# Earlier prefetch of the x tiles in the sync engine's loop, and a later wait on their arrival in the GpSimd loop

A Trainium2 kernel in raw Bass, reviewed for correctness before it was run.

## The reference

~~~python
import numpy as np
import jax
import jax.numpy as jnp
def _softmax(x, axis=-1):
    return jax.nn.softmax(x, axis=axis)
def _gelu(x):
    return jax.nn.gelu(x, approximate=True)
def _silu(x):
    return jax.nn.silu(x)
def _sigmoid(x):
    return jax.nn.sigmoid(x)
def _layernorm(x, axis=-1, eps=1e-05):
    m = jnp.mean(x, axis=axis, keepdims=True)
    v = jnp.var(x, axis=axis, keepdims=True)
    return (x - m) / jnp.sqrt(v + eps)
def _scatter_add(tgt, idx, src, axis=0):
    return tgt.at[idx].add(src)
def _segment_sum(src, seg, n):
    return jax.ops.segment_sum(src, seg, n)
kernel_name = 'mk_adaln_ffn_d2_seqx_r8_5d6784'
def setup_inputs(seed: int=0):
    np.random.seed(seed)
    _w = jnp.asarray
    def _rec_inputs():
        import jax
        import jax.numpy as jnp
        _rk = jax.random.key(seed)
        x = -0.000125 + 0.9999 * jax.random.normal(jax.random.fold_in(_rk, 1), (128, 32, 512), jnp.float32)
        _lenS = 32 - jax.random.randint(jax.random.fold_in(_rk, 7), (128,), 0, max(1, 32 // 4) + 1, jnp.int32)
        _lenS2 = 32 - jax.random.randint(jax.random.fold_in(_rk, 8), (128,), 0, max(1, 32 // 4) + 1, jnp.int32)
        cond_128 = 0.0061147 + 1.02565 * jax.random.normal(jax.random.fold_in(_rk, 11), (128, 128), jnp.float32)
        fside_S_0 = -0.022604 + 0.987366 * jax.random.normal(jax.random.fold_in(_rk, 12), (32,), jnp.float32)
        return (x, cond_128, fside_S_0)
    x, cond_128, fside_S_0 = _rec_inputs()
    def _L0_cond_setup():
        import jax, jax.numpy as jnp
        import numpy as np
        K = 8
        T = 1.0
        D_EMBD = 128
        IN_C = 32
        OUT_C = 32
        BS = 32
        H = 512
        HID = 128
        key = jax.random.key(seed)
        ks = jax.random.split(key, 10)
        s = lambda fan_in: 1.0 / np.sqrt(fan_in)
        return {'x': jax.random.normal(ks[0], (BS, IN_C, H), dtype=jnp.float32), 'embedding': jax.random.normal(ks[1], (BS, D_EMBD), dtype=jnp.float32), 'W0': jax.random.normal(ks[2], (D_EMBD, HID), dtype=jnp.float32) * s(D_EMBD), 'b0': jnp.zeros((HID,), dtype=jnp.float32), 'W1': jax.random.normal(ks[3], (HID, HID), dtype=jnp.float32) * s(HID), 'b1': jnp.zeros((HID,), dtype=jnp.float32), 'W2': jax.random.normal(ks[4], (HID, K), dtype=jnp.float32) * s(HID), 'b2': jnp.zeros((K,), dtype=jnp.float32), 'weight': jax.random.normal(ks[5], (K, OUT_C, IN_C, 1), dtype=jnp.float32) * s(IN_C), 'bias_k': jax.random.normal(ks[6], (K, OUT_C), dtype=jnp.float32) * 0.1}
    _L0_cond_all = _L0_cond_setup()
    _L0_cond_in = {k: v for k, v in _L0_cond_all.items() if k in ('W0', 'b0', 'W1', 'b1', 'W2', 'b2', 'weight', 'bias_k')}
    del _L0_cond_all
    def _L0_ffn_setup():
        import jax, jax.numpy as jnp
        import numpy as np
        NUM_EXPERTS = 4
        HIDDEN = 512
        RANK = 8
        ALPHA = 8.0
        SCALE = ALPHA / RANK
        key = jax.random.key(seed)
        ks = jax.random.split(key, 6)
        B, T, H, E, R = (4, 512, HIDDEN, NUM_EXPERTS, RANK)
        x = jax.random.normal(ks[0], (B, T, H), dtype=jnp.float32)
        W_up = jax.random.normal(ks[1], (H, H), dtype=jnp.float32) / np.sqrt(H)
        gate_w = jax.random.normal(ks[2], (E, H), dtype=jnp.float32) / np.sqrt(H)
        expert_bias = jnp.zeros((E,), dtype=jnp.float32)
        lora_A = jax.random.normal(ks[3], (E, R, H), dtype=jnp.float32) / np.sqrt(H)
        lora_B = jax.random.normal(ks[4], (E, H, R), dtype=jnp.float32) * 0.01
        return {'x': x, 'W_up': W_up, 'gate_w': gate_w, 'expert_bias': expert_bias, 'lora_A': lora_A, 'lora_B': lora_B}
    _L0_ffn_all = _L0_ffn_setup()
    _L0_ffn_in = {k: v for k, v in _L0_ffn_all.items() if k in ('W_up', 'gate_w', 'expert_bias', 'lora_A', 'lora_B')}
    del _L0_ffn_all
    def _L1_cond_setup():
        import jax, jax.numpy as jnp
        import numpy as np
        from jax import lax
        N, C_IN, L = (32, 32, 512)
        C_OUT, K, GROUPS = (32, 9, 4)
        C_DIM, PAD, STRIDE = (128, 4, 1)
        key = jax.random.key(seed)
        k1, k2, k3, k4, k5 = jax.random.split(key, 5)
        x = jax.random.normal(k1, (N, C_IN, L), dtype=jnp.float32)
        c = jax.random.normal(k2, (N, C_DIM), dtype=jnp.float32)
        weight = jax.random.normal(k3, (C_OUT, C_IN // GROUPS, K), dtype=jnp.float32)
        c_weight = jax.random.normal(k4, (C_OUT, C_DIM), dtype=jnp.float32)
        bias = jax.random.normal(k5, (C_OUT,), dtype=jnp.float32)
        return {'x': x, 'c': c, 'weight': weight, 'c_weight': c_weight, 'bias': bias}
    _L1_cond_all = _L1_cond_setup()
    _L1_cond_in = {k: v for k, v in _L1_cond_all.items() if k in ('weight', 'c_weight')}
    del _L1_cond_all
    def _L1_ffn_setup():
        import jax, jax.numpy as jnp
        import numpy as np
        BATCH, TOK, DIM, OUT = (4, 256, 512, 512)
        E, R, TOP_K = (8, 16, 2)
        SCALING = 16.0 / R
        key = jax.random.key(seed)
        ks = jax.random.split(key, 6)
        return {'x': jax.random.normal(ks[0], (BATCH, TOK, DIM), dtype=jnp.float32), 'W_base': jax.random.normal(ks[1], (OUT, DIM), dtype=jnp.float32) / np.sqrt(DIM), 'b_base': jax.random.normal(ks[2], (OUT,), dtype=jnp.float32) * 0.01, 'W_gate': jax.random.normal(ks[3], (E, DIM), dtype=jnp.float32) * 0.01, 'A': jax.random.normal(ks[4], (E, R, DIM), dtype=jnp.float32) / np.sqrt(DIM), 'B': jax.random.normal(ks[5], (OUT, OUT // OUT * R * 0 + R), dtype=jnp.float32)[None].repeat(E, 0) * 0.0 + jax.random.normal(ks[5], (E, OUT, R), dtype=jnp.float32) * 0.02}
    _L1_ffn_all = _L1_ffn_setup()
    _L1_ffn_in = {k: v for k, v in _L1_ffn_all.items() if k in ('W_base', 'b_base', 'W_gate', 'A', 'B')}
    del _L1_ffn_all
    return {'x': x, 'cond_128': cond_128, 'fside_S_0': fside_S_0, 'L0_cond_W0': _L0_cond_in['W0'], 'L0_cond_b0': _L0_cond_in['b0'], 'L0_cond_W1': _L0_cond_in['W1'], 'L0_cond_b1': _L0_cond_in['b1'], 'L0_cond_W2': _L0_cond_in['W2'], 'L0_cond_b2': _L0_cond_in['b2'], 'L0_cond_weight': _L0_cond_in['weight'], 'L0_cond_bias_k': _L0_cond_in['bias_k'], 'L0_ffn_W_up': _L0_ffn_in['W_up'], 'L0_ffn_gate_w': _L0_ffn_in['gate_w'], 'L0_ffn_expert_bias': _L0_ffn_in['expert_bias'], 'L0_ffn_lora_A': _L0_ffn_in['lora_A'], 'L0_ffn_lora_B': _L0_ffn_in['lora_B'], 'L1_cond_weight': _L1_cond_in['weight'], 'L1_cond_c_weight': _L1_cond_in['c_weight'], 'L1_ffn_W_base': _L1_ffn_in['W_base'], 'L1_ffn_b_base': _L1_ffn_in['b_base'], 'L1_ffn_W_gate': _L1_ffn_in['W_gate'], 'L1_ffn_A': _L1_ffn_in['A'], 'L1_ffn_B': _L1_ffn_in['B']}
def reference(x, cond_128, fside_S_0, L0_cond_W0, L0_cond_b0, L0_cond_W1, L0_cond_b1, L0_cond_W2, L0_cond_b2, L0_cond_weight, L0_cond_bias_k, L0_ffn_W_up, L0_ffn_gate_w, L0_ffn_expert_bias, L0_ffn_lora_A, L0_ffn_lora_B, L1_cond_weight, L1_cond_c_weight, L1_ffn_W_base, L1_ffn_b_base, L1_ffn_W_gate, L1_ffn_A, L1_ffn_B):
    import jax
    import jax.numpy as jnp
    def _L0_cond_ref(x, embedding, W0, b0, W1, b1, W2, b2, weight, bias_k):
        import jax, jax.numpy as jnp
        import numpy as np
        K = 8
        T = 1.0
        D_EMBD = 128
        IN_C = 32
        OUT_C = 32
        BS = 32
        H = 512
        HID = 128
        h = jax.nn.gelu(embedding @ W0 + b0, approximate=False)
        h = jax.nn.gelu(h @ W1 + b1, approximate=False)
        att = jax.nn.softmax((h @ W2 + b2) / T, axis=-1)
        agg_w = jnp.einsum('bk,koi->boi', att, weight[..., 0])
        agg_b = att @ bias_k
        out = jnp.einsum('boi,bih->boh', agg_w, x) + agg_b[:, :, None]
        return out
    def _L0_ffn_ref(x, W_up, gate_w, expert_bias, lora_A, lora_B):
        import jax, jax.numpy as jnp
        import numpy as np
        NUM_EXPERTS = 4
        HIDDEN = 512
        RANK = 8
        ALPHA = 8.0
        SCALE = ALPHA / RANK
        B, T, H = x.shape
        E = gate_w.shape[0]
        x_flat = x.reshape(-1, H)
        logits = x_flat @ gate_w.T + expert_bias
        top1 = jnp.argmax(logits, axis=-1)
        one_hot = jax.nn.one_hot(top1, E, dtype=x_flat.dtype)
        base_out = jnp.einsum('bth,oh->bto', x, W_up)
        z = jnp.einsum('nh,erh->ner', x_flat, lora_A)
        d = jnp.einsum('ner,ehr->neh', z, lora_B) * SCALE
        delta = jnp.einsum('neh,ne->nh', d, one_hot)
        return base_out + delta.reshape(B, T, H)
    def _L1_cond_ref(x, c, weight, c_weight, bias):
        import jax, jax.numpy as jnp
        import numpy as np
        from jax import lax
        N, C_IN, L = (32, 32, 512)
        C_OUT, K, GROUPS = (32, 9, 4)
        C_DIM, PAD, STRIDE = (128, 4, 1)
        out = lax.conv_general_dilated(x, weight, window_strides=(STRIDE,), padding=[(PAD, PAD)], dimension_numbers=('NCH', 'OIH', 'NCH'), feature_group_count=GROUPS)
        ctx = jnp.einsum('nd,od->no', c, c_weight)
        out = out + ctx[:, :, None] + bias[None, :, None]
        return out
    def _L1_ffn_ref(x, W_base, b_base, W_gate, A, B):
        import jax, jax.numpy as jnp
        import numpy as np
        BATCH, TOK, DIM, OUT = (4, 256, 512, 512)
        E, R, TOP_K = (8, 16, 2)
        SCALING = 16.0 / R
        result = jnp.einsum('bnd,od->bno', x, W_base) + b_base
        logits = jnp.einsum('bnd,ed->bne', x, W_gate)
        probs = jax.nn.softmax(logits.astype(jnp.float32), axis=-1)
        top_p, top_i = jax.lax.top_k(probs, TOP_K)
        top_p = top_p / jnp.sum(top_p, axis=-1, keepdims=True)
        top_p = top_p.astype(x.dtype)
        route_w = jnp.sum(jax.nn.one_hot(top_i, E, dtype=x.dtype) * top_p[..., None], axis=-2)
        h = jnp.einsum('bnd,erd->bner', x, A)
        hw = h * route_w[..., None]
        delta = jnp.einsum('bner,eor->bno', hw, B)
        return result + delta * SCALING
    x = x + _L0_ffn_ref(_L0_cond_ref(x, cond_128, L0_cond_W0, L0_cond_b0, L0_cond_W1, L0_cond_b1, L0_cond_W2, L0_cond_b2, L0_cond_weight, L0_cond_bias_k), L0_ffn_W_up, L0_ffn_gate_w, L0_ffn_expert_bias, L0_ffn_lora_A, L0_ffn_lora_B)
    x = x + _L1_ffn_ref(_L1_cond_ref(x, cond_128, L1_cond_weight, L1_cond_c_weight, fside_S_0), L1_ffn_W_base, L1_ffn_b_base, L1_ffn_W_gate, L1_ffn_A, L1_ffn_B)
    return x
_drawn_inputs = setup_inputs
def setup_inputs(seed=0):
    import zlib
    import numpy as np
    out = dict(_drawn_inputs(seed))
    spreads = {'L0_cond_b0': (0.0, 0.8),
     'L0_cond_b1': (0.0, 0.514),
     'L0_cond_b2': (0.0, 0.492),
     'L0_ffn_expert_bias': (0.0, 0.8)}
    factors = {'L0_cond_bias_k': 2.887,
     'L0_ffn_gate_w': 8.0,
     'L0_ffn_lora_A': 8.0,
     'L0_ffn_lora_B': 8.0,
     'L1_ffn_b_base': 64.0}
    for name, (base, spread) in spreads.items():
        noise = np.random.default_rng([zlib.crc32(name.encode()), seed]).standard_normal(out[name].shape)
        drawn = base * np.exp(spread * noise) if base else spread * noise
        out[name] = jnp.asarray(drawn.astype(out[name].dtype))
    for name, factor in factors.items():
        out[name] = (out[name] * factor).astype(out[name].dtype)
    return out
~~~

## The kernel before

This version passed the check below.

Parts that the change does not touch are left out, as marked.

~~~python
from contextlib import ExitStack
import concourse.bass as bass
from concourse import mybir
ALU = mybir.AluOpType
ACT = mybir.ActivationFunctionType
AX_X = mybir.AxisListType.X
F32 = mybir.dt.float32
F32R = mybir.dt.float32r
U32 = mybir.dt.uint32
P = 128
B = 128
C = 32
H = 512
SPT = P // C
NT = B // SPT
NQ = 4
NM = H // NQ
KC = H // P
E0, R0 = 4, 8
Z0 = E0 * R0
E1, R1 = 8, 16
KATT = 8
TAPS = 9
GROUPS = 4
GC = C // GROUPS
NP = 8
NB = H // NP
PADB = NB + 1
GP = 2
CG = C // GP
WIN = 2 * NP
PADT = TAPS + 2 * (NP - 1)
HALF = H // 2
L0W = H + Z0 + E0
L1W = HALF + P + E1
XQ = 16 * SPT
EARLY = 4 * P
SOON = 5
REST = 3
LOWEST = -3.4028234663852886e38
def adaln_ffn(nc, x, cond, fside, W0, b0, W1, b1, W2, b2, wmix, bias_k, w_up, gate_w,
# ... lines 42 to 44 left out
    rows_dram = nc.dram_tensor("agg_rows", [B * C], F32, kind="Internal").ap()
    mix_dram = nc.dram_tensor("agg_mix", [B, C * C], F32, kind="Internal").ap()
    with ExitStack() as ctx:
        def sb(name, shape, dt=F32):
            return ctx.enter_context(nc.sbuf_tensor(name, shape, dt))
        def sem(name):
            return ctx.enter_context(nc.semaphore(name))
        def bank(name, banks=1):
            return ctx.enter_context(nc.psum_tensor(name, [P, banks, 512], F32))
# ... lines 54 to 66 left out
        lane4 = sb("lane4", [P, SPT])
        tile_of = sb("tile_of", [P, NT])
        group_of, parity_of = sb("group_of", [C, GROUPS]), sb("parity_of", [C, GP])
        iota8, iota_e = sb("iota8", [P, E1]), sb("iota_e", [P, E0, R0])
# ... lines 71 to 74 left out
        att, attT = sb("att", [P, KATT]), sb("attT", [KATT, P])
        att_spread = sb("att_spread", [P, NT, KATT])
        agg_b = sb("agg_b", [P, C])
        biasT = sb("biasT", [P, GP, B])
        att_b = sb("att_b", [P, NT, KATT])
        wmix_t = sb("wmix_t", [P, C, KATT])
        rows = sb("rows", [P, B * C])
# ... lines 82 to 97 left out
        wk_s, mix_b = sb("wk_s", [KATT, C * C]), sb("mix_b", [B, C, C])
        mix_all = sb("mix_all", [P, NT, P])
        xtp = sb("xtp", [P, 2, H])
        beat = sb("beat", [P, 1])
# ... lines 102 to 120 left out
        in_small0, in_a1, in_fside, in_gate = sem("in_small0"), sem("in_a1"), sem("in_fside"), sem("in_gate")
        x_in = [sem("x_in0"), sem("x_in1")]
        rows_out, rows_in = sem("rows_out"), [sem("rows_in0"), sem("rows_in_rest")]
        xq_in, stored = [sem("xq_in0"), sem("xq_in1")], [sem("stored0"), sem("stored1")]
# ... lines 125 to 138 left out
                                                          sem("lb_copied"), sem("b1_copied"))
        fill_done, fill_hi, fill_lo = sem("fill_done"), sem("fill_hi"), sem("fill_lo")
        basep_ready, a1p_ready, g1p_ready = sem("basep_ready"), sem("a1p_ready"), sem("g1p_ready")
        prod_done, gsum_done, mixw_done = sem("prod_done"), sem("gsum_done"), sem("mixw_done")
        mix_done, y32_done, yhi_done, ylo_done = sem("mix_done"), sem("y32_done"), sem("yhi_done"), sem("ylo_done")
        up_done, gate0_step, z_ready, zt_done, zT_ready = (sem("up_done"), sem("gate0_step"), sem("z_ready"),
                                                           sem("zt_done"), sem("zT_ready"))
        upgate_done, basegate_done = sem("upgate_done"), sem("basegate_done")
        in_wk, mixb_done, mixb_ready, mixb_out, mix_in = (sem("in_wk"), sem("mixb_done"), sem("mixb_ready"),
                                                          sem("mixb_out"), sem("mix_in"))
        mix_zero, xtp_done = sem("mix_zero"), sem("xtp_done")
        lb_done, x1_done, x1b_done = sem("lb_done"), sem("x1_done"), sem("x1b_done")
        xqhi_done, xqlo_done, ct_done = sem("xqhi_done"), sem("xqlo_done"), sem("ct_done")
        conv_done, c32_done, chi_done, clo_done = sem("conv_done"), sem("c32_done"), sem("chi_done"), sem("clo_done")
        c32b_done = sem("c32b_done")
        base_done, gate1_step, m81_ready, e2_ready, hw_done = (sem("base_done"), sem("gate1_step"), sem("m81_ready"),
                                                               sem("e2_ready"), sem("hw_done"))
        zhi_done, slots_ready = sem("zhi_done"), sem("slots_ready")
        ht_done, hthi_done, htlo_done = sem("ht_done"), sem("hthi_done"), sem("htlo_done")
        delta_done, out_done = sem("delta_done"), sem("out_done")
        fills = []
        def up_columns(w, q):
            return w[:, :, 0:H].rearrange("p k (j q m) -> p q k j m", j=2, q=NQ)[:, q]
        for q in range(NQ):
            fills.append(((in_up[q * 2 // NQ], 32), [wup_raw[:, q, k * P:(k + 1) * P] for k in range(KC)], KC, NM,
                          up_columns(up_hi, q), up_columns(up_lo, q)))
        ga = [ga_raw[:, k * P:(k + 1) * P] for k in range(KC)]
        fills.append(((in_small0, 64), ga, KC, Z0 + E0, up_hi[:, :, H:L0W], up_lo[:, :, H:L0W]))
        LB_FILL = len(fills)
        fills.append(((lb_copied, 1), [lb_rep[:, q].rearrange("m a e r -> m (a e r)")
                                        for q in range(NQ)], NQ, NM, None, None))
        for k in range(KC):
            cols = slice(k * P, (k + 1) * P)
            fills.append(((basep_ready, KC), [base_p[:, dc, cols] for dc in range(KC)], KC, P,
                          base_hi[:, k, :, 0:HALF].rearrange("m j (k d) -> m j k d", k=2),
                          base_lo[:, k, :, 0:HALF].rearrange("m j (k d) -> m j k d", k=2)))
        fills.append(((a1p_ready, 1), [a1_p[:, k * P:(k + 1) * P] for k in range(KC)], KC, P,
                      base_hi[:, :, 0, HALF:HALF + P], base_lo[:, :, 0, HALF:HALF + P]))
        fills.append(((b1_copied, 1), [b1m_t[:, q].rearrange("m e r -> m (e r)") for q in range(NQ)], NQ, NM,
                      b1_hi[:].rearrange("p (m q) -> p q m", q=NQ), b1_lo[:].rearrange("p (m q) -> p q m", q=NQ)))
        fills.append(((g1p_ready, 1), [g1_p[:, k * P:(k + 1) * P] for k in range(KC)], KC, E1,
                      base_hi[:, :, 0, HALF + P:L1W], base_lo[:, :, 0, HALF + P:L1W]))
        NF = len(fills)
        NF1 = LB_FILL + 1
        NF2 = NF1 + KC
        bank_of = [ps_up[:, 0], ps_up[:, 1], ps_base[:, 0], ps_base[:, 1], ps_ct[:, 0], ps_turn[:, 0],
                   ps_base[:, 0], ps_base[:, 1], ps_ct[:, 0], ps_conv[:, 0],
                   ps_base[:, 0], ps_base[:, 1], ps_ct[:, 0]]
        bank_free = [None, None, None, None, (wmix_ready, 1), None,
                     (fill_lo, 3), (fill_lo, 4), (fill_lo, 5), (ctx_ready, 1),
                     (fill_lo, 7), (fill_lo, 8), (fill_lo, 9)]
        assert len(bank_of) == len(bank_free) == NF
        def fill_bank(n, parts=P):
            _, _, cnt, width, hi, _ = fills[n]
            v = bank_of[n][0:parts, 0:cnt * width].rearrange("p (k d) -> p k d", k=cnt)
            if n == LB_FILL or n < NQ:
                v = v.rearrange("p k (j m) -> p k j m", j=2)
            elif len(hi.shape) == 4:
                v = v.rearrange("p (j k) d -> p j k d", j=2)
            return v
        def lora_columns(w):
            return w.rearrange("p (j q m) -> p q j m", j=2, q=NQ)
        def once(tile):
            return not isinstance(tile, int) or 0 <= tile < NT
        def soon(tile):
            return isinstance(tile, int) and tile < SOON
        def after(eng, sem, count):
            if not isinstance(count, int) or count > 0:
                eng.wait_ge(sem, count)
        FIRST, LAST = 4, NT - 2
        STEPS = NT + 2
        def iterate(eng, body):
            for i in range(FIRST):
                body(i, i % 2)
            with eng.Fori(FIRST // 2, LAST // 2) as pair:
                body(pair * 2, 0)
                body(pair * 2 + 1, 1)
            for i in range(LAST, STEPS):
                body(i, i % 2)
        def pair_count(i, par, off):
            return (i + (off - (par + off) % 2)) * 8 + 16
        def chunk_major(c, gp):
            return c[:].rearrange("m k (b g o) -> m g b k o", b=SPT, g=GP)[:, gp]
        def turned(gp):
            return ps_ct[:, 0, gp * HALF:(gp + 1) * HALF].rearrange("m (b k o) -> m b k o", b=SPT, k=KC)
        def conv_columns(w):
            return w[:].rearrange("k g b (p o) -> k (b p) g o", p=NP)
        def conv_turns():
            return ps_mix[:, 0].rearrange("k (s g o) -> k s g o", s=WIN, g=GP)
        def columns_of(x):
            return x.rearrange("p (m j r) -> p j r m", j=2, r=NQ)
        def shifted(j):
            return x1s[:, NQ:NP, 0:NB] if j == 0 else x1s[:, 0:NQ, 1:PADB]
        ps_of = (ps_conv, ps_mix)
        def mix_columns(half):
            return mix_b[:, :, half * C // 2:(half + 1) * C // 2].rearrange("b i o -> b o i")
        def move_x(eng, gp, b):
            eng.dma_start(xq[:, gp, b], x1s[b * C + gp * CG:b * C + (gp + 1) * CG]).then_inc(xq_in[gp], 16)
        block = ctx.enter_context(nc.Block())
        @block.sync
        def _(sp):
            def load_x(t, par):
                sp.dma_start(xt[:, par], x_rows[bass.ds(t * P, P), :]).then_inc(x_in[par], 16)
            def load_base(half):
                k2 = slice(half * KC // 2, (half + 1) * KC // 2)
                sp.dma_start(wbase_raw[:, k2], w_base.rearrange("(k p) h -> p k h", p=P)[:, k2])\
                    .then_inc(in_base[half], 16)
            sp.dma_start(cond_s[:], cond).then_inc(in_cond, 16)
            sp.dma_start(W0_s[:], W0).then_inc(in_mlp[0], 16)
            sp.dma_start(b0_s[:], b0.rearrange("(p a) -> p a", a=1)).then_inc(in_mlp[0], 16)
            sp.dma_start(W1_s[:], W1).then_inc(in_mlp[1], 16)
            sp.dma_start(b1_s[:], b1.rearrange("(p a) -> p a", a=1)).then_inc(in_mlp[1], 16)
            sp.dma_start(W2_s[:], W2).then_inc(in_mlp[2], 16)
            sp.dma_start(b2_s[:], b2.partition_broadcast(P)).then_inc(in_mlp[2], 16)
            sp.dma_start(biask_s[:], bias_k).then_inc(in_bias, 16)
            sp.dma_start(wmix_s[:], wmix.rearrange("k o i a -> o k (i a)")).then_inc(in_mix, 16)
            for half in range(2):
                q2 = slice(half * NQ // 2, (half + 1) * NQ // 2)
                sp.dma_start(wup_raw[0:NB, q2], w_up.rearrange("(m j q) h -> j m q h", j=2, q=NQ)[0, :, q2])\
                    .then_inc(in_up[half], 16)
                if half == 0:
                    load_x(0, 0)
            sp.dma_start(wctx_s[:], wctx).then_inc(in_ctx, 16)
            sp.dma_start(wk_s[:], wmix.rearrange("k o i a -> k (o i a)")).then_inc(in_wk, 16)
            load_base(0)
            sp.wait_ge(aggb_ready, 1)
            sp.dma_start(rows_dram.rearrange("(b o) -> b o", b=B), agg_b[:]).then_inc(rows_out, 16)
            load_base(1)
            sp.wait_ge(rows_out, 16)
            sp.dma_start(rows[:, 0:EARLY], rows_dram[0:EARLY].partition_broadcast(P)).then_inc(rows_in[0], 16)
            load_x(1, 1)
            sp.dma_start(g1_raw[:], w_gate).then_inc(in_gate, 16)
            sp.dma_start(ebias_s[:], ebias.partition_broadcast(P)).then_inc(in_rows, 16)
            for g in range(GP):
                sp.dma_start(fside_s[:, g:g + 1], fside.rearrange("(g o a) -> g o a", g=GP, a=1)[g].unsqueeze(0)
                             .to_broadcast([NP, CG, 1])).then_inc(in_fside, 16)
            sp.dma_start(a1_raw[:], a1.rearrange("e r d -> (e r) d")).then_inc(in_a1, 16)
            sp.dma_start(bbase_s[:], b_base.partition_broadcast(P)).then_inc(in_rows, 16)
            def body(i, par):
                if once(i):
                    sp.wait_ge(x1_done, 2 * (i + 1))
                    for gp in range(GP):
                        for b in range(SPT // 2 + gp):
                            move_x(sp, gp, b)
                    if not isinstance(i, int) or i + 2 < NT:
                        load_x(i + 2, par)
                if isinstance(i, int) and i < REST:
                    part = (B * C - EARLY) // REST
                    cols = slice(EARLY + i * part, B * C if i == REST - 1 else EARLY + (i + 1) * part)
                    sp.dma_start(rows[:, cols], rows_dram[cols].partition_broadcast(P)).then_inc(rows_in[1], 16)
                if isinstance(i, int) and i == 1:
                    sp.wait_ge(mixb_ready, 2)
                    sp.dma_start(mix_dram, mix_b[:].rearrange("b i o -> b (i o)")).then_inc(mixb_out, 16)
                if isinstance(i, int) and i in (2, 3):
                    if i == 2:
                        sp.wait_ge(mixb_out, 16)
                        sp.wait_ge(mix_zero, 1)
                    for s in range((i - 2) * SPT // 2, (i - 1) * SPT // 2):
                        rows_s = slice(s * C, (s + 1) * C)
                        sp.dma_start(mix_all[rows_s, :, rows_s],
                                     mix_dram.rearrange("(t s) (i o) -> s i t o", s=SPT, o=C)[s]).then_inc(mix_in, 16)
                if once(i - 2):
                    sp.wait_ge(out_done, (i - 1) * 2)
                    sp.dma_start(out_rows[bass.ds((i - 2) * P, P), :], ot[:, par]).then_inc(stored[par], 16)
            iterate(sp, body)
            for par in range(2):
                sp.wait_ge(stored[par], 16 * (NT // 2))
        @block.gpsimd
        def _(pool):
            pool.memset(ident[:], 0.0).then_inc(ident_zero, 1)
            pool.wait_ge(ident_zero, 1)
            pool.affine_select(out=ident[:], in_=ident[:], compare_op=ALU.not_equal, fill=1.0, base=0,
                               pattern=[[-1, P]], channel_multiplier=1).then_inc(ident_ready, 1)
            pool.dma_start(ga_raw[0:Z0], lora_a.rearrange("e r h -> (e r) h")).then_inc(in_small0, 16)
            pool.dma_start(ga_raw[Z0:Z0 + E0], gate_w).then_inc(in_small0, 16)
            for j in range(2):
                pool.dma_start(lb_raw[j * NB:(j + 1) * NB].rearrange("m e q r -> m e (q r)"),
                               lora_b.rearrange("e (m j q) r -> j m e (q r)", j=2, q=NQ)[j]).then_inc(in_small0, 16)
            pool.dma_start(wconv_s[:], wconv.rearrange("o i k -> o (i k)")).then_inc(in_conv, 16)
            pool.iota(iota8[:], [[1, E1]], base=0, channel_multiplier=0,
                      allow_small_or_imprecise_dtypes=True).then_inc(consts_ready, 1)
            pool.iota(iota_e[:], [[1, E0], [0, R0]], base=0, channel_multiplier=0,
                      allow_small_or_imprecise_dtypes=True).then_inc(consts_ready, 1)
            pool.memset(x1s[:], 0.0).then_inc(consts_ready, 1)
            pool.memset(mix_all[:], 0.0).then_inc(mix_zero, 1)
            def make_prod(t):
                after(pool, gsum_done, t * 2)
                pool.tensor_tensor(prod[:], wmix_t[:], att_b[:, bass.ds(t, 1), :].to_broadcast([P, C, KATT]),
                                   ALU.mult).then_inc(prod_done, 1)
            def order_x(t, par):
                pool.tensor_copy(xtp[:, par].rearrange("p (j r m) -> p j r m", j=2, r=NQ), columns_of(xt[:, par]))\
                    .then_inc(xtp_done, 1)
            pool.wait_ge(in_small0, 64)
            for n in range(3):
                cp = pool.tensor_copy(lb_rep[:, :, n], lb_raw[:].rearrange("m e q r -> m q e r"))
            cp.then_inc(lb_copied, 1)
            pool.wait_ge(attb_ready, 1)
            pool.wait_ge(wmix_ready, 1)
            make_prod(0)
            make_prod(1)
            pool.dma_start(b1m_raw[:].rearrange("m e q r -> m e (q r)"),
                           bb1.rearrange("e (m q) r -> m e (q r)", q=NQ)).then_inc(in_b1, 16)
            def order_rows(to, w, done):
                for half in range(2):
                    cols = slice(half * HALF, (half + 1) * HALF)
                    cp = pool.tensor_copy(to[:, cols].rearrange("d (a k m) -> d a k m", a=2, k=NQ),
                                          w[:, cols].rearrange("d (m k a) -> d a k m", a=2, k=NQ))
                cp.then_inc(done, 1)
            pool.wait_ge(in_base[0], 16)
            for dc in range(KC // 2):
                order_rows(base_p[:, dc], wbase_raw[:, dc], basep_ready)
            pool.wait_ge(y32_done, 1)
            pool.wait_ge(yhi_done, 1)
            pool.tensor_tensor(y_lo[:], y32[:], y_hi[:], ALU.subtract).then_inc(ylo_done, 1)
            make_prod(2)
            pool.wait_ge(in_base[1], 16)
            for dc in range(KC // 2, KC):
                order_rows(base_p[:, dc], wbase_raw[:, dc], basep_ready)
            pool.wait_ge(in_a1, 16)
            order_rows(a1_p, a1_raw, a1p_ready)
            pool.wait_ge(in_gate, 16)
            order_rows(g1_p, g1_raw, g1p_ready)
            pool.wait_ge(x_in[0], 16)
            order_x(0, 0)
            pool.wait_ge(in_b1, 16)
            pool.tensor_copy(b1m_t[:], b1m_raw[:].rearrange("m e q r -> m q e r")).then_inc(b1_copied, 1)
            def body(i, par):
                if once(i - 1):
                    if once(i + 1):
                        pool.wait_ge(x_in[1 - par], (i + par) * 8 + 16)
                    for gp in range(GP):
                        pool.wait_ge(xqhi_done, 2 * i - 1 + gp)
                        pool.wait_ge(xq_in[gp], i * XQ)
                        pool.tensor_tensor(xq_lo[:, gp], xq[:, gp], xq_hi[:, gp], ALU.subtract)\
                            .then_inc(xqlo_done, 1)
                    if isinstance(i, int) and i == 1:
                        pool.wait_ge(in_rows, 32)
                    pool.wait_ge(x1_done, 2 * i)
                    after(pool, out_done, (i - 2) * 2)
                    for j in range(2):
                        pool.tensor_tensor(columns_of(x1b[:, 1 - par])[:, j], shifted(j), columns_of(bbase_s[:])[:, j],
                                           ALU.add).then_inc(x1b_done, 1)
                if isinstance(i, int) and i + 3 < SOON:
                    make_prod(i + 3)
                if once(i + 1):
                    if not once(i - 1):
                        pool.wait_ge(x_in[1 - par], 16)
                    order_x(i + 1, 1 - par)
                if once(i + 1):
                    pool.wait_ge(y32_done, i + 2)
                    pool.wait_ge(yhi_done, i + 2)
                    pool.tensor_tensor(y_lo[:], y32[:], y_hi[:], ALU.subtract).then_inc(ylo_done, 1)
            iterate(pool, body)
        @block.scalar
        def _(act):
            for half in range(2):
                q2 = slice(half * NQ // 2, (half + 1) * NQ // 2)
                act.dma_start(wup_raw[NB:P, q2], w_up.rearrange("(m j q) h -> j m q h", j=2, q=NQ)[1, :, q2])\
                    .then_inc(in_up[half], 16)
            act.wait_ge(ident_ready, 1)
            act.activation(h1T[:, 0:1], ident[:, 0:1], ACT.Gelu).then_inc(table_loaded, 1)
            act.wait_ge(in_mlp[0], 32)
            act.wait_ge(mlp_done, 1)
            act.wait_ge(table_loaded, 1)
            act.activation(h1T[:], ps_mix[:, 0, 0:P], ACT.Gelu, bias=b0_s[:, 0:1]).then_inc(gelu_done, 1)
            act.wait_ge(in_mlp[1], 32)
            act.wait_ge(mlp_done, 2)
            act.activation(h2T[:], ps_mix[:, 0, 0:P], ACT.Gelu, bias=b1_s[:, 0:1]).then_inc(gelu_done, 1)
            act.activation(ex[:, 0:1], ident[:, 0:1], ACT.Exp).then_inc(table_loaded, 1)
            def high_part(n):
                act.wait_ge(fill_done, n + 1)
                if n == LB_FILL:
                    v = fill_bank(n, 3 * Z0)
                    act.activation(lora_columns(lb_w[0:2 * Z0]), v[0:2 * Z0], ACT.Copy).then_inc(fill_hi, 1)
                    act.activation(lora_columns(lb_tmp[2 * Z0:]), v[2 * Z0:], ACT.Copy).then_inc(fill_hi, 1)
                else:
                    act.activation(fills[n][4], fill_bank(n), ACT.Copy).then_inc(fill_hi, 1)
            def x_high(i, gp):
                act.wait_ge(xq_in[gp], i * XQ)
                after(act, conv_done, 2 * i - 3 + gp)
                act.activation(xq_hi[:, gp], xq[:, gp], ACT.Copy).then_inc(xqhi_done, 1)
            def z_high(t):
                act.wait_ge(zt_done, t + 1)
                act.activation(zT[:], ps_turn[0:3 * Z0, 0, 0:P], ACT.Copy).then_inc(zhi_done, 1)
            def conv_out(t):
                act.wait_ge(conv_done, 2 * t + 1)
                after(act, ct_done, 2 * t - 1)
                for b in range(SPT):
                    cols = slice(b * NB, (b + 1) * NB)
                    act.activation(c32[:, 0, cols], ps_of[0][:, 0, cols], ACT.Identity,
                                   bias=biasT[:, 0, bass.ds(t * SPT + b, 1)]).then_inc(c32_done, 1)
            def y_high(t):
                act.wait_ge(y32_done, t + 1)
                act.activation(y_hi[:], y32[:], ACT.Copy).then_inc(yhi_done, 1)
            act.wait_ge(att_step, 3)
            act.wait_ge(table_loaded, 2)
            act.activation(ex[:], lg[:], ACT.Exp, bias=negm[:, 0:1], accum_out=exsum[:, 0:1]).then_inc(exp_done, 1)
            act.wait_ge(taps_ready, 1)
            act.wait_ge(masks_ready, 6)
            windows = bass.AP(taps, 0, [[GC * PADT, C], [1, WIN], [PADT, GC], [1, NP]])
            for g in range(GP):
                act.activation(taps_q[:, :, g], windows, ACT.Copy, scale=parity_of[:, g:g + 1])\
                    .then_inc(taps_ready, 1)
            for n in range(LB_FILL):
                high_part(n)
            y_high(0)
            high_part(LB_FILL)
            act.wait_ge(conv_turned, 1)
            act.activation(conv_columns(conv_hi), conv_turns(), ACT.Copy).then_inc(convhi_ready, 1)
            def body(i, par):
                if once(i - 1):
                    x_high(i, 0)
                if once(i - 2):
                    act.wait_ge(m81_ready, i - 1)
                    act.activation(e2[:], m81[:, 0:1], ACT.Exp, bias=m81[:, 1:2], scale=-1.0).then_inc(e2_ready, 1)
                if once(i - 1):
                    x_high(i, 1)
                if once(i - 2):
                    act.wait_ge(ht_done, i - 1)
                    act.activation(hT_hi[:], ps_turn[:, 0, 0:P], ACT.Copy).then_inc(hthi_done, 1)
                if isinstance(i, int) and i == 0:
                    high_part(NF1)
                    high_part(NF1 + 1)
                if once(i - 1):
                    conv_out(i - 1)
                if once(i):
                    z_high(i)
                if isinstance(i, int) and i == 0:
                    for n in range(NF1 + 2, NF2):
                        high_part(n)
                if once(i - 1):
                    act.wait_ge(ct_done, i * 2)
                    for gp in range(GP):
                        act.activation(chunk_major(c_hi, gp), turned(gp), ACT.Copy).then_inc(chi_done, 1)
                if once(i):
                    act.wait_ge(x1_done, 2 * (i + 1))
                    for gp in range(GP):
                        for b in range(SPT // 2 + gp, SPT):
                            move_x(act, gp, b)
                if once(i + 1):
                    y_high(i + 1)
                if isinstance(i, int) and i == 0:
                    for n in range(NF2, NF):
                        high_part(n)
                    act.wait_ge(mixb_done, 1)
                    act.activation(mix_columns(0), ps_conv[:, 0].rearrange("b (o i) -> b o i", i=C), ACT.Copy)\
                        .then_inc(mixb_ready, 1)
            iterate(act, body)
        @block.vector
        def _(dve):
            dve.wait_ge(ident_ready, 1)
            dve.tensor_reduce(quad[:], ident[:].rearrange("p (j r) -> p j r", j=SPT), AX_X, ALU.add)\
                .then_inc(masks_ready, 1)
            dve.tensor_reduce(lane4[:], ident[:].rearrange("p (t j) -> p j t", j=SPT), AX_X, ALU.add)\
                .then_inc(masks_ready, 1)
            dve.tensor_reduce(tile_of[:], ident[:].rearrange("p (t j) -> p t j", j=SPT), AX_X, ALU.add)\
                .then_inc(masks_ready, 1)
            dve.tensor_reduce(group_of[:], ident[0:C, 0:C].rearrange("p (g r) -> p g r", g=GROUPS), AX_X, ALU.add)\
                .then_inc(masks_ready, 1)
            dve.wait_ge(masks_ready, 4)
            dve.tensor_tensor(parity_of[:], group_of[:, 0:GP], group_of[:, GP:GROUPS], ALU.add).then_inc(masks_ready, 1)
            dve.memset(gl0[:], LOWEST).then_inc(masks_ready, 1)
            dve.memset(taps[:], 0.0).then_inc(taps_zero, 1)
            def low_part(n):
                dve.wait_ge(fill_hi, n + 1 + (n >= LB_FILL))
                if n == LB_FILL:
                    dve.tensor_tensor(lora_columns(lb_w[2 * Z0:]), fill_bank(n, 3 * Z0)[2 * Z0:],
                                      lora_columns(lb_tmp[2 * Z0:]), ALU.subtract).then_inc(fill_lo, 1)
                else:
                    dve.tensor_tensor(fills[n][5], fill_bank(n), fills[n][4], ALU.subtract).then_inc(fill_lo, 1)
            def mix_sums(t, half):
                if half == 0:
                    dve.wait_ge(prod_done, t + 1)
                    after(dve, mixw_done, t * 2)
                o2 = slice(half * C // 2, (half + 1) * C // 2)
                dve.tensor_reduce(gsum[:, o2], prod[:, o2], AX_X, ALU.add).then_inc(gsum_done, 1)
            def mix_blocks(t, half):
                if half == 0:
# ... lines 517 to 522 left out
            def y_sum(t):
                if isinstance(t, int) and t == EARLY // P:
                    dve.wait_ge(rows_in[1], 16 * REST)
                dve.wait_ge(mix_done, t + 1)
                after(dve, ylo_done, t)
                dve.tensor_tensor(y32[:], ps_mix[:, 0].rearrange("p (k r) -> p k r", k=KC),
                                  rows[:, bass.ds(t * P, P)].unsqueeze(1).to_broadcast([P, KC, P]),
# ... lines 530 to 549 left out
            dve.wait_ge(masks_ready, 6)
            dve.tensor_tensor(att_spread[:], tile_of[:].unsqueeze(2).to_broadcast([P, NT, KATT]),
                              att[:].unsqueeze(1).to_broadcast([P, NT, KATT]), ALU.mult)\
                .then_inc(spread_ready, 1)
            dve.wait_ge(att_turned, 1)
# ... lines 555 to 564 left out
            dve.wait_ge(attb_done, 1)
            dve.tensor_copy(att_b[:], ps_conv[:, 0, 0:NT * KATT].rearrange("p (t k) -> p t k", k=KATT))\
                .then_inc(attb_ready, 1)
            mix_sums(0, 0)
# ... lines 569 to 594 left out
            def x1_sum(t, par):
                if isinstance(t, int) and t == 0:
                    dve.wait_ge(consts_ready, 3)
                after(dve, xq_in[0], t * XQ)
# ... lines 599 to 635 left out
            def body(i, par):
# ... lines 637 to 692 left out
                if once(i - 2):
                    turned_low(i - 2)
                if isinstance(i, int) and i == 0:
                    low_part(NF1)
                    low_part(NF1 + 1)
# ... lines 698 to 715 left out
                if once(i + 1):
                    y_sum(i + 1)
                if isinstance(i, int) and i == 0:
                    for n in range(NF1 + 2, NF):
                        low_part(n)
# ... lines 721 to 728 left out
        def _(pe):
# ... lines 730 to 763 left out
            pe.wait_ge(lane_copied, 1)
            pe.matmul(ps_conv[:, 0, 0:NT * KATT], lane_rep[:].rearrange("p j o -> p (j o)"),
                      att_spread[:].rearrange("p t k -> p (t k)"), start=True, stop=True)\
                .then_inc(attb_done, 1)
            def up_half(t, j, cols, done, turn=None):
                into = ps_up[:, j, 0:cols.stop - cols.start]
                for k in range(KC):
                    if k == 1 and turn is not None:
                        turn(t)
                    for w in (up_hi, up_lo):
                        pe.matmul(into, y_hi[:, k], w[:, k, cols], start=(k == 0 and w is up_hi),
                                  stop=False, skip_group_check=True)
                if j == 1:
                    pe.wait_ge(ylo_done, t + 1)
                for k in range(KC):
                    mm = pe.matmul(into, y_lo[:, k], up_hi[:, k, cols], start=False,
                                   stop=(k == KC - 1), skip_group_check=True)
                mm.then_inc(done, 1)
            def conv(t, gp, turn=None):
# ... lines 783 to 787 left out
                for n, (rhs, w) in enumerate(((xq_hi, conv_hi), (xq_hi, conv_lo), (xq_lo, conv_hi))):
                    if n == 2:
                        if turn is not None:
                            turn(t - 1)
                        pe.wait_ge(xqlo_done, 2 * t + gp + 1)
# ... lines 793 to 797 left out
            def turn_hw(t):
                pe.wait_ge(hw_done, t + 1)
                pe.wait_ge(zT_ready, t + 2 if once(t + 1) else NT)
                pe.transpose(ps_turn[:, 0, 0:P], hw[:].rearrange("p e r -> p (e r)"), ident[:])\
                    .then_inc(ht_done, 1)
# ... lines 803 to 814 left out
            def mix(t, par):
                pe.wait_ge(x_in[par], pair_of_x(t, par))
                if isinstance(t, int) and t < SOON:
                    pe.wait_ge(mixw_done, (t + 1) * 2)
                    weights = mix_w[:].rearrange("p b o -> p (b o)")
                else:
                    weights = mix_all[:, bass.ds(t, 1), :].rearrange("p t o -> p (t o)")
                if isinstance(t, int) and t == 1:
                    pe.wait_ge(conv_ready, 1)
                if once(t - 2):
# ... lines 825 to 856 left out
            def body(i, par):
                last = isinstance(i, int) and i >= NT
                if once(i):
                    pe.wait_ge(yhi_done, i + 1)
                    after(pe, x1_done, i)
                    up_half(i, 1, slice(HALF, L0W), upgate_done)
                if once(i) and not once(i - 1):
                    up_half(i, 0, slice(0, HALF), up_done)
                if isinstance(i, int) and i == 0:
                    for n in range(NF1, NF2):
                        fill(n)
                    pe.wait_ge(fill_lo, NF1)
                if isinstance(i, int) and i == 1:
                    pe.wait_ge(consts_ready, 3)
                    pe.wait_ge(fill_lo, NF)
                    pe.wait_ge(mixb_ready, 2)
                    pe.wait_ge(slots_ready, 1)
                if once(i - 1):
                    if last and once(i - 2):
                        turn_hw(i - 2)
                    conv(i - 1, 0, turn_hw if once(i - 2) and not last else None)
                    conv(i - 1, 1)
                elif last:
# ... lines 880 to 895 left out
                if once(i + 1):
                    mix(i + 1, 1 - par)
                if isinstance(i, int) and i == 0:
                    for n in range(NF2, NF):
                        fill(n)
# ... lines 901 to 905 left out
                if once(i - 1):
                    for j, width, done in ((0, L1W, basegate_done), (1, HALF, base_done)):
# ... lines 908 to 919 left out
                        mm.then_inc(done, 1)
                if isinstance(i, int) and i == FIRST - 1:
                    pe.wait_ge(mix_in, 16 * SPT)
            iterate(pe, body)
_INS = ['x', 'cond_128', 'fside_S_0', 'L0_cond_W0', 'L0_cond_b0', 'L0_cond_W1', 'L0_cond_b1', 'L0_cond_W2',
# ... lines 925 to 927 left out
def kernel(**inputs):
# ... lines 929 to 934 left out
    for name in _INS:
        a = _np.ascontiguousarray(inputs[name])
        arrays[f"in_{name}"] = a
        args.append(nc.dram_tensor(f"in_{name}", a.shape, _mybir.dt.from_np(a.dtype), kind="ExternalInput").ap())
    out = nc.dram_tensor("out_x", (B, C, H), F32, kind="ExternalOutput")
# ... lines 940 to 942 left out
~~~

## The change

The load of tile i+2 into the two-slot `xt` buffer used to be issued only after tile i's residual sum and its moves. It is now issued at the head of each sync-engine trip, as soon as `ylo_done` shows that tile i has gone through the mix and its low part has been formed. GpSimd also waits for the next tile only after its `xq_lo` subtractions, so that work no longer sits behind a load. The aim is to hide the latency of the x load behind the rest of the tile's work.

~~~diff
--- before.py
+++ after.py
@@ -275,14 +275,15 @@
             sp.dma_start(a1_raw[:], a1.rearrange("e r d -> (e r) d")).then_inc(in_a1, 16)
             sp.dma_start(bbase_s[:], b_base.partition_broadcast(P)).then_inc(in_rows, 16)
             def body(i, par):
                 if once(i):
+                    if not isinstance(i, int) or i + 2 < NT:
+                        sp.wait_ge(ylo_done, i + 1)
+                        load_x(i + 2, par)
                     sp.wait_ge(x1_done, 2 * (i + 1))
                     for gp in range(GP):
                         for b in range(SPT // 2 + gp):
                             move_x(sp, gp, b)
-                    if not isinstance(i, int) or i + 2 < NT:
-                        load_x(i + 2, par)
                 if isinstance(i, int) and i < REST:
                     part = (B * C - EARLY) // REST
                     cols = slice(EARLY + i * part, B * C if i == REST - 1 else EARLY + (i + 1) * part)
                     sp.dma_start(rows[:, cols], rows_dram[cols].partition_broadcast(P)).then_inc(rows_in[1], 16)
@@ -363,17 +364,17 @@
             pool.wait_ge(in_b1, 16)
             pool.tensor_copy(b1m_t[:], b1m_raw[:].rearrange("m e q r -> m q e r")).then_inc(b1_copied, 1)
             def body(i, par):
                 if once(i - 1):
-                    if once(i + 1):
-                        pool.wait_ge(x_in[1 - par], (i + par) * 8 + 16)
                     for gp in range(GP):
                         pool.wait_ge(xqhi_done, 2 * i - 1 + gp)
                         pool.wait_ge(xq_in[gp], i * XQ)
                         pool.tensor_tensor(xq_lo[:, gp], xq[:, gp], xq_hi[:, gp], ALU.subtract)\
                             .then_inc(xqlo_done, 1)
                     if isinstance(i, int) and i == 1:
                         pool.wait_ge(in_rows, 32)
+                    if once(i + 1):
+                        pool.wait_ge(x_in[1 - par], (i + par) * 8 + 16)
                     pool.wait_ge(x1_done, 2 * i)
                     after(pool, out_done, (i - 2) * 2)
                     for j in range(2):
                         pool.tensor_tensor(columns_of(x1b[:, 1 - par])[:, j], shifted(j), columns_of(bbase_s[:])[:, j],
~~~

## The check

The check is the build for the chip, then a run in the instruction-level simulator with its race detector on. The run must end, and the outputs must be finite and agree with the reference within bounds. The ways it can end:

A. it passes
B. a data race: two accesses to the same memory (SBUF, PSUM or DRAM) that nothing orders, a PSUM bank conflict among them
C. a semaphore race: a wait that different increments can meet, or an increment or clear that is not ordered with a wait and can change what the wait sees
D. deadlock or hang: instructions wait on each other for ever, whether the build finds the cycle, the simulator stops, or the run times out
E. NaN or inf turns up in an output or on the way
F. wrong values: finite, but they differ from the reference by more than the check allows
G. a read of memory that was never written or still holds another tile's data, or an access out of bounds
H. the build refuses the kernel: no space, an operand or instruction that the hardware rules do not allow, or a check of the builder such as low-precision accumulation
I. the chip stops the program with an error

## The review, before the run

**What the change must protect.** `load_x(i + 2, par)` overwrites `xt[:, par]`, which holds tile i. Two readers of that slot can be seen or inferred:
- PE's `mix(i)`, which waits on `x_in[par]`.
- GpSimd's `order_x(i, par)`, which copies `columns_of(xt[:, par])` into `xtp`.

The old guard was `x1_done >= 2 * (i + 1)`. The residual sum needs `xtp`, so that guard came after both readers. The new guard is `sp.wait_ge(ylo_done, i + 1)`.

**PE reader.** `y_lo` of tile i waits for `y32_done`. That follows `dve.wait_ge(mix_done, t + 1)`, so `mix(i)` has finished. Safe for every i.

**GpSimd reader, i >= 1.** In pool `body(i-1)`, `order_x(i, ...)` stands before the `y_lo` subtraction that raises `ylo_done` to i+1. GpSimd completes its own stream in order, and the passing version already relies on that: `order_rows` attaches its increment to the second copy only. Safe in the unrolled trips and in the `Fori` trips.

**GpSimd reader, i = 0.** The order in the prologue is the opposite:
1. `pool.wait_ge(y32_done, 1)`, `pool.wait_ge(yhi_done, 1)`, then `y_lo` with `.then_inc(ylo_done, 1)`. `ylo_done` is now 1.
2. `make_prod(2)`, a wait on `in_base[1]`, two `order_rows` on `base_p`, a wait on `in_a1` with its `order_rows`, and a wait on `in_gate` with its `order_rows`.
3. Only then `pool.wait_ge(x_in[0], 16)` and `order_x(0, 0)`, which reads `xt[:, 0]`.

In `body(0)` the sync engine waits for `ylo_done >= 1`, met by step 1, and issues `load_x(2, 0)` into `xt[:, 0]`. Its earlier waits are `aggb_ready >= 1` and `rows_out >= 16`. Neither follows `order_x(0, 0)`, and `xtp_done` is not waited on here. The DMA write of tile 2 and the GpSimd read of tile 0 are therefore unordered.

The window is real. Between steps 1 and 3 GpSimd runs a 256-element product and eight 256-element copies, and it may wait on three loads. The Trainium skill's DMA page puts a transfer's fixed cost near 2 µs, so a 256 KiB load can land inside that window. `xtp[:, 0]` could then hold tile 2's rows, and tile 0's residual would be wrong. The race detector should object first, because the pair has no ordering edge.

**Semaphore `x_in`.** The pool wait `(i + par) * 8 + 16` is correct for tile i+1. For i=1 it gives 32 on slot 0, and for i=2 it gives 32 on slot 1. Moving it below the `xq_lo` work keeps it before `order_x(i + 1, ...)`. Loads 0 and 2 are not in flight together, since `ylo_done >= 1` implies PE saw `x_in[0]` at 16. Load 2's increments are not ordered against the prologue's `wait_ge(x_in[0], 16)`. That wait can still only be met by load 0, so a semaphore report is possible but less likely.

**Deadlock.** `ylo_done >= i + 1` comes from pool `body(i-1)`. That trip needs tile i, loaded by sync `body(i-2)`, and the moves of tile i-2. Neither depends on sync `body(i)`. The mix DMAs of trips 1 to 3 are still issued before PE's `mix_in` wait. No cycle found.

**Other uses.** `move_x` still follows `x1_done`. `ot`, `x1s`, `xq` and the PSUM banks keep their guards. The last loads are still cut off by `i + 2 < NT`. No shape, dtype or numeric expression changes.

**Least trusted place:** `sp.wait_ge(ylo_done, i + 1)` at i = 0, against the prologue's late `order_x(0, 0)`.

Chances: A 4%, B 81%, C 8%, D 2%, E 0%, F 4%, G 1%, H 0%, I 0%.

Forecast: B

## The result

The version failed with a data race.

~~~text
RaceCondition: Single-core race (core 0)
READ(xt) without proper synchronization with prior op WRITE(xt) that updates x_in0 to 32, but this READ only waited on x_in0 >= 16. The prior op is SDMA packets on HWDGE queue of SP (qSPDynamicHW) engines 0,1,2,3,4,5,6,7,8,9,10,11,12,13,14,15 (#25 on engine 0).
Prior Instruction I-80 :  SP DMACopy wait:S[ylo_done]>=1 out=[dt.float32@xt_set:[[1024, 128], [1, 512]]] in=[dt.float32@in_x_set+131072:[[512, 128], [1, 512]]] queue=qSPDynamicHW mode=Copy oob_is_err=True cce_op=AluOpType.bypass single_packet=False ant_dge_precooked=True  update:S[x_in0]+=16
Current Instruction I-267 :  PL TensorCopy wait:S[x_in0]>=16 out=[dt.float32@xtp_set:[[1024, 128], [1, 512]]] in=[dt.float32@xt_set:[[1024, 128], [1, 8], [8, 64]]]  update:S[xtp_done]++1
~~~

## The repair

A later version passed the same check. Against the failing version:

~~~diff
--- before.py
+++ after.py
@@ -271,18 +271,20 @@
             sp.dma_start(ebias_s[:], ebias.partition_broadcast(P)).then_inc(in_rows, 16)
             for g in range(GP):
                 sp.dma_start(fside_s[:, g:g + 1], fside.rearrange("(g o a) -> g o a", g=GP, a=1)[g].unsqueeze(0)
                              .to_broadcast([NP, CG, 1])).then_inc(in_fside, 16)
             sp.dma_start(a1_raw[:], a1.rearrange("e r d -> (e r) d")).then_inc(in_a1, 16)
             sp.dma_start(bbase_s[:], b_base.partition_broadcast(P)).then_inc(in_rows, 16)
             def body(i, par):
                 if once(i):
                     if not isinstance(i, int) or i + 2 < NT:
+                        if isinstance(i, int) and i == 0:
+                            sp.wait_ge(xtp_done, 1)
                         sp.wait_ge(ylo_done, i + 1)
                         load_x(i + 2, par)
                     sp.wait_ge(x1_done, 2 * (i + 1))
                     for gp in range(GP):
                         for b in range(SPT // 2 + gp):
                             move_x(sp, gp, b)
                 if isinstance(i, int) and i < REST:
                     part = (B * C - EARLY) // REST
                     cols = slice(EARLY + i * part, B * C if i == REST - 1 else EARLY + (i + 1) * part)
~~~

## Why

**The fault.** The change replaces the guard on the early load. Before it, `load_x(i + 2, par)` stood after `sp.wait_ge(x1_done, 2 * (i + 1))`. Now it stands after `sp.wait_ge(ylo_done, i + 1)`.

The load overwrites `xt[:, par]`, which still holds tile i. GpSimd reads that slot in `order_x(i, par)`. The new guard is sound only if that read comes before the increment that brings `ylo_done` to i + 1.

**Trips i >= 1.** It does. In GpSimd's `body(i-1)`, `order_x(i, ...)` stands ahead of the `y_lo` subtraction that raises `ylo_done` to i + 1.

**Trip i = 0.** It does not. The GpSimd prologue runs in this order:

1. `pool.tensor_tensor(y_lo[:], y32[:], y_hi[:], ALU.subtract).then_inc(ylo_done, 1)` brings `ylo_done` to 1.
2. `make_prod(2)` and four `order_rows` calls follow, with waits on `in_base[1]`, `in_a1` and `in_gate`.
3. `pool.wait_ge(x_in[0], 16)` and `order_x(0, 0)` come after these.

After step 1 the sync engine may issue `load_x(2, 0)`. Nothing orders that write against the read in step 3.

**The message, decoded.**
- The write I-80 waits on `S[ylo_done]>=1`, which is i + 1 at i = 0.
- Its source offset is 131072 = 256 × 512, so row 256, which is the first row of tile 2 (2 × 128).
- It brings `x_in0` to 32: load 0 gave 16 and load 2 gives the other 16.
- The read I-267 is a `TensorCopy` from `xt` into `xtp` that waits for `x_in0 >= 16`. Of the GpSimd code only the prologue waits for 16 on `x_in[0]`. The similar wait in `body(0)` is on `x_in[1]`, and the loop's waits on `x_in[0]` start at 32. The read is therefore `order_x(0, 0)`.

The detector saw the load as the earlier operation and the copy as the later one, with a wait that covers only load 0.

**The repair.** The lines that remove the fault are `if isinstance(i, int) and i == 0:` and `sp.wait_ge(xtp_done, 1)`. In the code printed, only `order_x` increments `xtp_done`, and its first call is `order_x(0, 0)`. A value of 1 therefore means that the copy has finished reading `xt[:, 0]`, and only then is tile 2's load issued.

This is a cure, because the overwrite really waits for the reader. No cycle is seen: the sync engine's loads that GpSimd waits for ahead of `order_x(0, 0)` are all issued before the sync engine's loop, and the later version passed.

`sp.wait_ge(ylo_done, i + 1)` stays and still orders the load after `mix(i)` and, for i >= 1, after `order_x(i, ...)`. The other part of the first change, the later GpSimd wait `(i + par) * 8 + 16` on `x_in[1 - par]`, is left untouched by the repair and has nothing to do with the failure.

**Not settled.** The message does not show whether tile 2's bytes had landed when the copy read them, nor what the output would have been. The code that reads `xtp` is left out, so the effect on the residual is an inference.

## On a chip

It could do harm on a chip: if tile 2's load lands before `order_x(0, 0)` reads, `xtp` takes tile 2's rows, or a mixture, in place of tile 0's, with nothing in the code to report it. This rests on the code, which has no wait between the two, and on the Trainium skill's architecture overview, which says that the engines run independently and synchronize only through semaphores. How often the load would win was not run.

## The review in hindsight

The review was right in both cause and letter. The step that decided it was checking whether the increment of `ylo_done` follows `order_x`, separately for the prologue and for the loop: "**GpSimd reader, i = 0.** The order in the prologue is the opposite". It named the exact pair that the tool later printed, `load_x(2, 0)` against `order_x(0, 0)`.

Its finding that trips i >= 1 are safe is borne out by the repair, which adds a wait at i = 0 only and passes.

One small flaw: "The residual sum needs `xtp`" is stated as a fact, though the lines that would show it are left out. What the page supports is weaker: the old guard passed the race detector, so `x1_done >= 2` must have followed the copy in some way.

## What to carry to other kernels

When a load into a reused slot is moved earlier and given a new semaphore, list every reader of the slot and show that each one finishes before the increment the load now waits for. Do this separately for the prologue and the loop body, because the same two instructions may stand in the opposite order there, as `order_x` and the `y_lo` subtraction do here. If only the first trip breaks the order, a wait on that reader's own completion semaphore in that trip is a repair to consider, as here; check that it covers every reader left unordered and that it adds no cycle of waits.
